# A change to a kernel

A Trainium2 kernel in raw Bass. Each change is traced through the code before it is run; then its result is given, and at the end why.

## The inputs

From the reference program:

~~~python
kernel_name = 'mk_prb_d2_jaxref_r4_8b3d3a'
~~~

The reference program's inputs, by name, type and shape:

~~~text
L0_attn_x: float32 [8, 1024, 256]
L0_attn_Wq: float32 [256, 256]
L0_attn_Wk: float32 [256, 256]
L0_attn_Wv: float32 [256, 256]
L0_attn_Wo: float32 [256, 256]
L0_ffn_W_gate: float32 [256, 8]
L0_ffn_b_gate: float32 [8]
L0_ffn_W1: float32 [8, 256, 256]
L0_ffn_b1: float32 [8, 256]
L0_ffn_W2: float32 [8, 256, 256]
L0_ffn_b2: float32 [8, 256]
L1_attn_Wq: float32 [256, 256]
L1_attn_Wk: float32 [256, 256]
L1_attn_Wv: float32 [256, 256]
L1_attn_Wo: float32 [256, 256]
L1_attn_bo: float32 [256]
L1_ffn_We: float32 [8, 256, 256]
L1_ffn_be: float32 [8, 256]
L1_ffn_Wg: float32 [256, 8]
L1_ffn_bg: float32 [8]
~~~

## The kernel

This version passes the check below. Parts that the changes do not touch are left out, as marked.

~~~python
from contextlib import ExitStack
import concourse.bass as bass
from concourse import mybir
F32 = mybir.dt.float32
BF16 = mybir.dt.bfloat16
I32 = mybir.dt.int32
ALU = mybir.AluOpType
ACT = mybir.ActivationFunctionType
AX_X = mybir.AxisListType.X
P = 128
BANK = 512
NB, T, D = 8, 1024, 256
H, DH = 16, 16
E = 8
GR = 16
EPS = 1e-5
TINY = 1e-12
LOWEST = -3.0e38
LAYERS = 2
NT = T // P
KD = D // P
GH = 4
NG = H // GH
HS = 32
VW = DH + 1
VROW = H * VW + HS - VW
CH = T // BANK
HT = NT // CH
NP = 2 * KD
STACK = 6 * DH
# ... lines 31 to 38 left out
NSETS = CH * NG
# ... lines 40 to 43 left out
def pieces_of(n):
    c = n // NG
    return [(j, t, a, min(a + BANK, (t + 1) * P)) for a in range(0, (c + 1) * BANK, BANK)
            for j in range(GH) for t in range(c * HT, (c + 1) * HT)]
PIECES = [(n, k) for n in range(NSETS) for k in range(len(pieces_of(n)))]
PER_STEP = len(PIECES) // NU
MAX0 = -10
TURN = [MAX0 + (max(i for i, (m, _) in enumerate(PIECES) if m == n) + 1) // PER_STEP for n in range(NSETS)]
assert len(PIECES) == PER_STEP * NU and all(a + 1 < b for a, b in zip(TURN, FIRST))
NTILE = 2 * T // P + E - 1
SLOTS = NTILE * P
# ... lines 55 to 80 stand in the diff
    return q if rest == 0 and 0 <= q < NR else None
def at_step(g, steps):
    keys = steps.items() if isinstance(steps, dict) else enumerate(steps)
    return [(k, run_at(g, d)) for k, d in keys if run_at(g, d) is not None]
def unit(g):
    q, u = divmod(g, NU)
    return (q, u) if 0 <= q < NR else None
# ... lines 88 to 93 left out
def tile_hidden(g):
    tile = tile_turned(g, 1)
    return tile if tile and layer(tile[0]) == 0 else None
def tile_out(g, later=0):
    for stage, of in ((1, 1), (2, 0)):
        tile = tile_turned(g, stage + later)
        if tile and layer(tile[0]) == of:
            return tile
    return None
def set_ended(g):
    return [(q, n) for n, q in at_step(g, [u + 2 for u in LAST])]
# ... lines 105 to 112 left out
DIAG_NO = {u: n for n, u in enumerate(u for u in range(NU) if is_diag(u))}
NDIAG = len(DIAG_NO)
MXRING, STRING = 3, 4
def uses():
    mx, st = {}, {}
    for g in range(BEGIN, NR * NU + END - NU):
        if tile_turned(g):
            st["tokens", *tile_turned(g)] = len(st)
        work = maxima_at(g)
        turns = at_step(g, TURN)
# ... lines 123 to 135 stand in the diff
                    mx["proj", q, c, n] = len(mx)
                for t, q in at_step(g, VALUES):
# ... lines 138 to 147 stand in the diff
        for _, q in at_step(g, [GATE_ROWS]):
            mx["pos", q] = len(mx)
            for c in range(CH):
                mx["gateT", q, c] = len(mx)
    return mx, st
MX, ST = uses()
def attention_moe_kernel(nc, A, out):
    ctx = ExitStack()
    with ctx:
        def sb(name, shape, dt=F32):
            return ctx.enter_context(nc.sbuf_tensor(name, shape, dt))
        def sem(name):
            return ctx.enter_context(nc.semaphore(name))
        wqk = [sb(f"wqk{l}", [P, 2, KD, D]) for l in range(LAYERS)]
        wvg = [sb(f"wvg{l}", [P, KD, D + E]) for l in range(LAYERS)]
        wo = [sb(f"wo{l}", [P, KD, D]) for l in range(LAYERS)]
        wbias = [sb(f"wbias{l}", [P, D]) for l in range(LAYERS)]
        bg = [sb(f"bg{l}", [P, E]) for l in range(LAYERS)]
# ... lines 166 to 169 left out
        ys = sb("ys", [P, YRING, D])
        yk = sb("yk", [P, GRING, D])
        x = sb("x", [P, 2, NT, D])
        xn = sb("xn", [P, NT, D])
        xnT = sb("xnT", [P, KD, T])
        parts = sb("parts", [P, KD, 2, 3, BANK], BF16)
        rest = sb("rest", [P, 2, BANK])
        k_first = sb("k_first", [P, NG, GH, BANK], BF16)
        k_second = sb("k_second", [P, 2, GH, BANK], BF16)
        qs = sb("qs", [P, NG, GH, BANK], BF16)
        v = sb("v", [P, 2, NT, VROW])
        probs = sb("probs", [P, 2, GH, BANK])
        oraw = sb("oraw", [P, BANK])
# ... lines 183 to 189 stand in the diff
        osum = sb("osum", [P, 2, HT, GH])
        stats = sb("stats", [P, NT, 6])
        mv = sb("mv", [P, NT, 2])
        rstd = sb("rstd", [P, NT])
# ... lines 194 to 200 stand in the diff
        gs = sb("gs", [P, NT, E])
        gtot = sb("gtot", [P, NT])
        ginv = sb("ginv", [P, NT])
        rank = graw
        gate = sb("gate", [P, NT, GR])
        cgt = sb("cgt", [P, NT, E, E])
        cge = sb("cge", [P, NT, E, E])
        earlier = sb("earlier", [P, E, E])
        before = sb("before", [P, P], BF16)
        ones = sb("ones", [P, P], BF16)
        steps = sb("steps", [P, E, NT])
        tile_no = sb("tile_no", [P, NTILE, E])
# ... lines 213 to 217 left out
        base = sb("base", [P, E])
# ... lines 219 to 227 left out
        w_dram = [nc.dram_tensor(f"w_tiles{l}", (E * P, n), F32, kind="Internal").ap()
                  for l, n in enumerate((W_ALL, KD * D))]
        xg_dram = [nc.dram_tensor(f"x_slots{c}", (SLOTS, D), F32, kind="Internal").ap() for c in range(2)]
# ... lines 231 to 236 left out
        w_attn = [sem(f"w_attn{l}") for l in range(LAYERS)]
        wqk_ready = sem("wqk_ready")
        w_packed = [sem(f"w_packed{l}") for l in range(LAYERS)]
        slots_clear = sem("slots_clear")
        cleared = sem("cleared")
        consts = sem("consts")
        x_loaded = [[sem(f"x_loaded{b}{c}") for c in range(CH)] for b in range(2)]
        x_stored = [[sem(f"x_stored{b}{c}") for c in range(CH)] for b in range(2)]
        stat_ready = sem("stat_ready")
        rstd_ready = sem("rstd_ready")
        xn_ready = sem("xn_ready")
        mx_full = sem("mx_full")
        mx_read = sem("mx_read")
# ... lines 250 to 267 left out
        combined = sem("combined")
        msplit_ready = sem("msplit_ready")
        mrow_loaded = sem("mrow_loaded")
        masked = sem("masked")
        probs_used = sem("probs_used")
        o_read = sem("o_read")
# ... lines 274 to 280 stand in the diff
        block = ctx.enter_context(nc.Block())
        PROGRAM = range(BEGIN, NR * NU + END - NU)
        def apart(eng):
            eng.sem_inc(waits_passed, 1)
# ... lines 285 to 293 left out
            def link(ins):
                count[0] += 1
                ins.then_inc(s, 1)
                eng.wait_ge(s, count[0])
# ... lines 298 to 303 left out
        def _(sp):
            def load(dst, src, s):
                sp.dma_start(dst, src).then_inc(s, 16)
            def load_attention(l):
                load(wqk_raw[l][:, 0], A["wk"][l].rearrange("(k p) n -> p k n", p=P), w_attn[l])
                load(wqk_raw[l][:, 1], A["wq"][l].rearrange("(k p) n -> p k n", p=P), w_attn[l])
                load(wvg[l][:], A["wvg"][l].rearrange("(k p) n -> p k n", p=P), w_attn[l])
                load(wo[l][:], A["wo"][l].rearrange("(k p) n -> p k n", p=P), w_attn[l])
                load(wbias[l][:], A["wbias"][l], w_attn[l])
                load(bg[l][:], A["bg"][l].partition_broadcast(P), w_attn[l])
            def x_rows(q, c):
                return x[:, q % 2, c * HT:(c + 1) * HT]
            def load_x(q, c):
                sp.dma_start(x_rows(q, c),
                             A["x"][batch(q)].rearrange("(c t p) d -> c p t d", p=P, c=CH)[c]).then_inc(x_loaded[q % 2][c], 16)
            def store_x(q, c):
                sp.wait_ge(mx_read, mx_done("y", q, 2 * c + 1))
                sp.wait_ge(combined, q * NPICK + (c + 1) * NPICK // CH)
                sp.dma_start(out[batch(q)].rearrange("(c t p) d -> c p t d", p=P, c=CH)[c],
                             x_rows(q, c)).then_inc(x_stored[q % 2][c], 16)
            def store_parts(q, c, tile):
                for m in range(2):
                    sp.wait_ge(parts_ready, parts_no(q, c, 2 * tile + m) + 1)
                    for half_tile in range(2):
                        rows = slice(half_tile * DH * GH, (half_tile + 1) * DH * GH)
                        sp.dma_start(qk_dram[q % 2, c, 2 * tile + half_tile, m].rearrange("a p t -> p a t"),
                                     parts[rows, tile, m]).then_inc(qk_stored[tile], 16)
            def load_stack(q, n, m, buf, s):
                c, g = n // NG, n % NG
                sp.wait_ge(qk_stored[g // 2], (q * CH + c + 1) * 64)
                src = qk_dram[q % 2, c, g, m].rearrange("a (d h) t -> (a d) (h t)", h=GH)
                row = 0
                for a, b in BLOCKS[m]:
                    rows = (b - a) * DH
                    sp.dma_start(buf[row:row + rows].rearrange("p h t -> p (h t)"),
                                 src[a * DH:b * DH]).then_inc(s, 16)
                    row += rows
            def scores_done(q, n):
                if q >= 0:
                    sp.wait_ge(st_read, st_done("unit", q, LAST[n], GH - 1))
# ... lines 344 to 353 left out
            def load_maxima(q, n):
                sp.wait_ge(mx_read, mx_done("turn", q, n))
                for a in range(MROWS):
                    row = qs[STACK + a:STACK + a + 1, n % NG].rearrange("p h (n q) -> p (h n) q", q=P)
                    sp.dma_start(row, mT[a * GH * HT:(a + 1) * GH * HT, :]).then_inc(mrow_loaded, 16)
            def load_tokens(q, t):
                m = tile_no_of(q, t)
                if t == 0:
                    sp.wait_ge(scattered, (q + 1) * NPICK * 16)
                if m >= XRING:
                    sp.wait_ge(st_full, st_done("tokens", *divmod(m - XRING, NTILE)))
                sp.dma_start(xg[:, m % XRING], xg_dram[q % 2][t * P:(t + 1) * P]).then_inc(xg_loaded[m % XRING], 16)
            def load_weights(q, t):
                m = tile_no_of(q, t)
                l = layer(q)
                if t == 0:
                    sp.wait_ge(experts_ready, q + 1)
                    sp.wait_ge(w_packed[l], 16 * (3 if l == 0 else 1) * E)
                if m >= WRING:
                    sp.wait_ge(st_full, st_done("out", *divmod(m - WRING, NTILE)))
                width = W_ALL if l == 0 else KD * D
                e = sp.value_load(expert[0:1, q % 2, t:t + 1], min_val=0, max_val=E - 1)
                sp.dma_start(wt[:, m % WRING, 0:width], w_dram[l][bass.ds(e * P, P)]).then_inc(wt_loaded[m % WRING], 16)
            def store_tile(q, t):
                m = tile_no_of(q, t)
                sp.wait_ge(st_read, st_done("out", q, t))
                sp.dma_start(y_dram[q % 2][t * P:(t + 1) * P], ys[:, m % YRING]).then_inc(y_stored[m % YRING], 16)
            def step(g):
                if tile_out(g, 1):
                    store_tile(*tile_out(g, 1))
                if tile_turned(g, -2):
# ... lines 385 to 391 stand in the diff
                        store_parts(q, c, n // 2)
                for n, q in at_step(g, LOAD_Q):
                    load_q(q, n)
                for n, q in at_step(g, LOAD_K):
                    load_k(q, n)
                for c, q in at_step(g, STORE):
                    if layer(q) == LAYERS - 1:
                        store_x(q, c)
                for c, q in at_step(g, LOAD_X):
                    if q >= 2 and layer(q) == 0:
                        sp.wait_ge(x_stored[q % 2][c], 16 * (batch(q) // 2))
                        load_x(q, c)
            for c in range(CH):
                load_x(0, c)
            load_attention(0)
            for c in range(CH):
# ... lines 408 to 417 stand in the diff
                for b in range(2):
                    sp.wait_ge(x_stored[b][c], 16 * (NB // 2))
        @block.gpsimd
        def _(pool):
            link = own_chain(pool, pool_done)
            def deviations(q, c):
                ts = slice(c * HT, (c + 1) * HT)
                pool.wait_ge(stat_ready, q * CH + c + 1)
                link(pool.tensor_scalar(rstd[:, ts], mv[:, ts, 1], EPS, None, ALU.add))
# ... lines 427 to 433 stand in the diff
                    in_=xn[:, a // 2], in_offset=None).then_inc(scattered, 16)
            def gather(q, a):
                m = q * NPICK + a
# ... lines 437 to 440 left out
                need(pool, combined, m - GRING + 1)
# ... lines 442 to 445 left out
            def causal(q, u):
                pool.wait_ge(st_read, st_done("unit", q, u, GH - 1))
                tri = probs[:, u % 2, :, 0:P]
                pool.affine_select(out=tri, in_=tri, compare_op=ALU.is_ge, fill=0.0, base=0,
                                   pattern=[[0, GH], [1, P]], channel_multiplier=-1).then_inc(masked, 1)
            def low_parts(q, c, n):
                pool.wait_ge(mid_ready, parts_no(q, c, n) + 1)
                m = 2 if n % 2 == 0 else 0
                pool.tensor_tensor(parts[:, n // 2, n % 2, m], rest[:, n % 2], parts[:, n // 2, n % 2, 1],
                                   ALU.subtract).then_inc(parts_ready, 1)
            def step(g):
                for c, q in at_step(g, DEVIATIONS):
                    deviations(q, c)
                if unit(g) and is_diag(unit(g)[1]):
                    causal(*unit(g))
                for (c, n), q in at_step(g - 1, PROJ):
                    low_parts(q, c, n)
                for a, q in at_step(g, SCATTER):
                    scatter(q, a)
# ... lines 465 to 522 stand in the diff
            def exponentials(q, u, j):
                w = unit_cols(u)[1]
                if j == 0:
                    need(act, probs_used, q * NU + u - 1)
                ps = full("unit", q, u, j)
                act.activation(probs[:, u % 2, j, 0:w], ps[:, 0:w], ACT.Exp, scale=DH ** -0.5).then_inc(st_read, 1)
# ... lines 529 to 541 left out
            def take_result(q, t):
# ... lines 543 to 546 left out
                act.activation(ys[:, m % YRING], ps[:, 0:D], ACT.Copy).then_inc(st_read, 1)
            def take_set(q, n):
                act.wait_ge(probs_used, q * NU + LAST[n] + 1)
                if (q, n) != (0, 0):
                    last = divmod(q * NSETS + n - 1, NSETS)
                    act.wait_ge(mx_full, mx_done("set", *last))
                act.activation(oraw[:], po[:], ACT.Copy).then_inc(o_read, 1)
            def take_x(q, c, k):
                ps = full("xT", q, c, k)
                act.activation(xnT[:, k, c * BANK:(c + 1) * BANK], ps[:], ACT.Copy).then_inc(st_read, 1)
# ... lines 557 to 562 left out
            def middle_parts(q, c, n):
                act.wait_ge(mx_read, mx_done("proj", q, c, n))
                act.activation(parts[:, n // 2, n % 2, 1], rest[:, n % 2], ACT.Copy).then_inc(mid_ready, 1)
            def take_values(q, t):
                if q == 0 and t == 0:
                    act.wait_ge(consts, 2)
# ... lines 569 to 575 left out
                act.activation(graw[:, t], ps[:, D:D + E], ACT.Copy).then_inc(st_read, 1)
            def take_output(q, c, k):
# ... lines 578 to 581 left out
                act.activation(attn[:, k], ps[:], ACT.Copy).then_inc(st_read, 1)
            def step(g):
                if tile_turned(g):
                    take_tokens(*tile_turned(g))
                if unit(g):
                    exponentials(*unit(g), 0)
                for q, n in set_ended(g):
                    take_set(q, n)
                if tile_hidden(g):
# ... lines 591 to 596 stand in the diff
                    high_parts(q, c, n)
                for t, q in at_step(g, VALUES):
# ... lines 599 to 606 stand in the diff
                    exponentials(*unit(g), 3)
                for _, q in at_step(g, [GATES + 1]):
                    if layer(q) == 1:
                        act.wait_ge(logits_ready, q // 4 * 2 + q % 2 + 1)
                        act.activation(graw[:], gs[:], ACT.Exp).then_inc(gexp_ready, 1)
# ... lines 612 to 619 stand in the diff
            def full(*key):
                dve.wait_ge(mx_full, MX[key] + 1)
                return pmx[MX[key] % MXRING]
            def statistics(q, c, half_chunk):
                ts = range(c * HT + half_chunk * 2, c * HT + half_chunk * 2 + 2)
                if half_chunk == 0:
# ... lines 626 to 631 stand in the diff
                link(ins)
                for t in ts:
                    ins = dve.bn_aggr(mv[:, t], stats[:, t])
                if half_chunk:
                    ins.then_inc(stat_ready, 1)
            def normalise(q, c, half_chunk):
                if half_chunk == 0:
                    dve.wait_ge(rstd_ready, q * CH + c + 1)
                    if q >= 1 and c == 0:
                        dve.wait_ge(scattered, q * NPICK * 16)
                for t in range(c * HT + half_chunk * 2, c * HT + half_chunk * 2 + 2):
                    dve.tensor_scalar(xn[:, t], x[:, q % 2, t], mv[:, t, 0:1], rstd[:, t:t + 1], ALU.subtract,
                                      ALU.mult).then_inc(xn_ready, 1)
            def maximum(q, n, k):
                j, t, a, b = pieces_of(n)[k]
                col = j * HT + t % HT
                if k == 0 and q * NSETS + n >= 2:
                    dve.wait_ge(msplit_ready, q * NSETS + n - 1)
                src = full("max", q, n, k)[:, 0:b - a]
                if b < (t + 1) * P:
                    dve.tensor_reduce(rmax0[:, col:col + 1], src, AX_X, ALU.max).then_inc(mx_read, 1)
                else:
                    if a:
                        dve.wait_ge(mx_read, mx_done("max", q, n, k - GH * HT))
                    dve.tensor_tensor_reduce(
                        out=src, in0=src, in1=mask[:, BANK - (b - a):BANK], op0=ALU.add,
                        op1=ALU.max, scale=1.0, scalar=rmax0[:, col:col + 1] if a else LOWEST,
                        accum_out=rmax[:, n % 2, col:col + 1]).then_inc(mx_read, 1)
            def gates(q, part):
                l = layer(q)
                tile_e = lambda a: a[:].unsqueeze(2).broadcast_to([P, NT, E])
                value, picked = gs[:], gate[:, :, 0:E]
# ... lines 664 to 669 stand in the diff
                elif part == 1 and l == 1:
                    link(dve.tensor_reduce(gtot[:], value, AX_X, ALU.max))
                elif part == 2 and l == 1:
                    dve.tensor_tensor(value, value, tile_e(gtot), ALU.subtract).then_inc(logits_ready, 1)
# ... lines 674 to 701 left out
                elif part == 13 and l == 1:
                    link(dve.reciprocal(ginv[:], gtot[:]))
                    dve.tensor_tensor(picked, picked, tile_e(ginv), ALU.mult).then_inc(gate_ready, 1)
                elif part == 14:
                    dve.wait_ge(mx_read, mx_done("pos", q))
# ... lines 707 to 740 left out
                elif part == 25:
                    dve.tensor_scalar(expert[:, q % 2, 0:NTILE], tsum[:], -1.0, None, ALU.add).then_inc(experts_ready, 1)
            def attention_output(q, n):
                g, c = n % NG, n // NG
                if n == NG:
                    dve.wait_ge(st_full, st_done("oT", q, 0, KD - 1))
                if n == 0 and q >= 1:
                    dve.wait_ge(st_full, st_done("oT", q - 1, CH - 1, KD - 1))
                src = full("set", q, n)[:].rearrange("p (t h d) -> p t h d", h=GH, d=HS)
                total = osum[:, n % 2]
                link(dve.tensor_scalar(total, src[:, :, :, DH], TINY, None, ALU.max))
                link(dve.reciprocal(total, total))
                dst = otok[:, :, g * GH * DH:(g + 1) * GH * DH]
                dve.tensor_tensor(dst.rearrange("p t (h d) -> p t h d", d=DH), src[:, :, :, 0:DH],
                                  total.unsqueeze(3).broadcast_to([P, HT, GH, DH]),
                                  ALU.mult).then_inc(mx_read, 1)
            def add_attention(q, b):
                if b == 2:
                    dve.wait_ge(combined, (q + 1) * NPICK)
                ps = full("y", q, b)
                rows = x[:, q % 2, 2 * b:2 * b + 2].rearrange("p t d -> p (t d)")
                dve.tensor_tensor(rows, ps[:], rows, ALU.add).then_inc(mx_read, 1)
            def combine(q, a):
                m = q * NPICK + a
                dve.wait_ge(gathered[m % GRING], 16 * (m // GRING + 1))
                if a == 0:
                    dve.wait_ge(mx_read, mx_done("y", q, 1))
                if a % 2:
                    dve.wait_ge(combined, m)
                row = x[:, q % 2, a // 2]
                dve.scalar_tensor_tensor(out=row, in0=yk[:, m % GRING], scalar=gpick[:, q % 2, a:a + 1],
                                         in1=row, op0=ALU.mult, op1=ALU.add).then_inc(combined, 1)
# ... lines 773 to 782 stand in the diff
                dve.tensor_copy(mT[:], ps[:].bitcast(BF16)[0:MROWS * GH * HT, 0:P]).then_inc(mx_read, 1)
            def split_projection(q, c, n):
                p = parts_no(q, c, n)
                dve.wait_ge(hi_ready, p + 1)
                need(dve, parts_ready, p - 1)
                m = 0 if n % 2 == 0 else 2
                dve.tensor_tensor(rest[:, n % 2], pmx[MX["proj", q, c, n] % MXRING][:],
                                  parts[:, n // 2, n % 2, m], ALU.subtract).then_inc(mx_read, 1)
            def take_places(q):
                ps = full("pos", q)
# ... lines 793 to 828 stand in the diff
                dve.wait_ge(w_attn[l], 96)
                for m in range(2):
                    for k in range(KD):
# ... lines 832 to 843 stand in the diff
            pe.wait_ge(consts, 1)
            def mx(*key):
                need(pe, mx_read, MX[key] - MXRING + 1)
                return pmx[MX[key] % MXRING]
            def st(*key):
                need(pe, st_read, ST[key] - STRING + 1)
                return pst[ST[key] % STRING]
            def scores(q, u, j):
# ... lines 852 to 857 stand in the diff
                keys = k_first[:, n % NG] if k < HT else k_second[:, n % 2]
                pe.matmul(ps[:, 0:w], keys[0:SROWS, j, k % HT * P:(k % HT + 1) * P],
                          qs[0:SROWS, n % NG, j, a:a + w], start=True, stop=True).then_inc(st_full, 1)
# ... lines 861 to 868 stand in the diff
                if k == GH * HT:
                    pe.wait_ge(k_second_loaded[n % 2], (2 * q + (n - NG) // 2 + 1) * 48)
                bk = mx("max", q, n, k)
                keys = k_first[:, n % NG] if a == 0 else k_second[:, n % 2]
                pe.matmul(bk[:, 0:b - a], qs[0:STACK, n % NG, j, t % HT * P:(t % HT + 1) * P],
                          keys[0:STACK, j, 0:b - a], start=True, stop=True).then_inc(mx_full, 1)
# ... lines 875 to 881 left out
            def hidden(q, t):
                m = tile_no_of(q, t)
                pe.wait_ge(wt_loaded[m % WRING], 16 * (m // WRING + 1))
                pe.wait_ge(st_read, st_done("tokens", q, t))
                ps = st("hidden", q, t)
                for j in range(KD):
                    for k in range(KD):
                        a = k * D + j * P
                        mm = pe.matmul(ps[:, j * P:(j + 1) * P], wt[:, m % WRING, a:a + P], xgT[:, m % 2, k],
                                       start=(k == 0), stop=(k == KD - 1))
                mm.then_inc(st_full, 1)
            def expert_out(q, t):
                m = tile_no_of(q, t)
                if layer(q) == 0:
                    pe.wait_ge(st_read, st_done("hidden", q, t))
# ... lines 897 to 906 left out
            def attend(q, u):
# ... lines 908 to 912 left out
                else:
                    pe.wait_ge(st_read, st_done("unit", q, u, GH - 1))
# ... lines 915 to 921 left out
            def turn(ps, src, k):
# ... lines 923 to 925 left out
            def turn_maxima(q, n):
                pe.wait_ge(msplit_ready, q * NSETS + n + 1)
                bk = mx("turn", q, n)
                pe.transpose(bk[:].bitcast(BF16)[0:MROWS * GH * HT, 0:P], mparts[:], identb[:]).then_inc(mx_full, 1)
            def turn_set(q, n):
                pe.wait_ge(o_read, q * NSETS + n + 1)
                bk = mx("set", q, n)
                for t in range(HT):
                    mm = pe.transpose(bk[:, t * P:(t + 1) * P], oraw[:, t * P:(t + 1) * P], ident[:])
                mm.then_inc(mx_full, 1)
            def turn_output(q, c):
                pe.wait_ge(mx_read, mx_done("set", q, (c + 1) * NG - 1))
                for k in range(KD):
                    turn(st("oT", q, c, k), otok, k)
            def project_output(q, b):
                c, l = b // 2, layer(q)
                pe.wait_ge(st_read, st_done("oT", q, c, KD - 1))
                pe.wait_ge(mx_read, mx_done("gateT", q, CH - 1))
                ps = mx("y", q, b)
# ... lines 945 to 951 stand in the diff
                                       wo[l][:, k], start=False, stop=(k == KD - 1), skip_group_check=True)
                mm.then_inc(mx_full, 1)
            def find_places(q):
                pe.wait_ge(picks_ready, q + 1)
                ps = mx("pos", q)
                pe.matmul(ps[:, 0:NT * E], before[:], picks[:].rearrange("p t e -> p (t e)"), start=True, stop=False,
# ... lines 958 to 980 left out
            def values(q, t):
                l = layer(q)
                if t == 0:
                    pe.wait_ge(w_attn[l], 96)
                pe.wait_ge(st_read, st_done("xT", q, t // HT, KD - 1))
# ... lines 986 to 990 left out
            def turn_x(q, c, k):
                pe.wait_ge(xn_ready, q * NT + (c + 1) * HT)
                if q >= 1 and c == 0 and k == 0:
                    pe.wait_ge(mx_full, mx_done("proj", q - 1, CH - 1, NP - 1))
                turn(st("xT", q, c, k), xn[:, c * HT:(c + 1) * HT], k)
            def step(g):
                work = maxima_at(g)
                if tile_turned(g):
                    turn_tokens(*tile_turned(g))
# ... lines 1000 to 1012 stand in the diff
                            project(q, c, n)
                        for t, q in at_step(g, VALUES):
# ... lines 1015 to 1026 stand in the diff
                    find_places(q)
                    for c in range(CH):
                        turn_gates(q, c)
            for g in PROGRAM:
                step(g)
def kernel(**inputs):
# ... lines 1033 to 1036 left out
    def biases(expert_bias, out_bias):
        rows = np.zeros((P, D), expert_bias.dtype)
# ... lines 1039 to 1054 left out
    arrays, A = {}, {}
    def declare(name, a):
        a = np.ascontiguousarray(a)
        arrays[f"in_{name}"] = a
        return nc.dram_tensor(f"in_{name}", a.shape, mybir.dt.from_np(a.dtype), kind="ExternalInput").ap()
    for name, a in data.items():
        A[name] = declare(name, a)
    for name, both in per_layer.items():
        A[name] = [declare(f"{name}{l}", a) for l, a in enumerate(both)]
# ... lines 1064 to 1067 left out
~~~

## The check

Each version is built for the chip and then run in the instruction-level simulator with its race detector on. The run must end, and the outputs must be finite and agree with the reference within bounds. A version can fail by a data race, a semaphore race, a deadlock, NaN or inf, wrong values, a read of memory that it has not written, or a refusal by the build. The simulator fills memory that was never written with NaN and refuses most reads of bytes that still belong to an earlier tile.

## Change 1, to the kernel above

~~~diff
--- before.py
+++ after.py
@@ -55,26 +55,27 @@
 XRING, WRING, YRING, GRING = 2, 3, 2, 8
 W_OUT, W_BIAS, W_ALL = KD * D, 2 * KD * D, 2 * KD * D + KD
 NPICK = 2 * NT
-STATS = {0: (-43, -42), 1: (-39, -38)}
-DEVIATIONS = {0: -41, 1: -37}
-NORMALISE = {0: (-40, -39), 1: (-36, -35)}
-XT = {(0, 0): -38, (0, 1): -37, (1, 0): -34, (1, 1): -33}
-VALUES = (-36, -35, -34, -33, -32, -31, -30, -29)
-GATES = -28
+STATS = {0: (-46, -45), 1: (-40, -39)}
+DEVIATIONS = {0: -44, 1: -38}
+NORMALISE = {0: (-43, -42), 1: (-37, -36)}
+XT = {(0, 0): -41, (0, 1): -40, (1, 0): -35, (1, 1): -34}
+VALUES = (-39, -38, -37, -36, -33, -32, -31, -30)
+GATES = -29
 GATE_PLACES = [0, 2, 3] + list(range(8, 19)) + list(range(24, 36))
 GATE_ROWS = GATES + 5
-SCATTER = tuple(-20 + a // 2 for a in range(NPICK))
-PROJ = {(0, 0): -27, (0, 1): -25, (0, 2): -23, (0, 3): -21, (1, 0): -19, (1, 1): -17, (1, 2): -15, (1, 3): -13}
+SCATTER = tuple(-21 + a // 2 for a in range(NPICK))
+PROJ = {(0, 0): -28, (0, 1): -26, (0, 2): -20, (0, 3): -18, (1, 0): -12, (1, 1): -10, (1, 2): -4, (1, 3): -2}
 LOAD_Q = (-19, -15, -8, 0, 4, 8, 12, 16)
-LOAD_K = (-19, -15, -8, 0, -8, 0, 24, 32)
-TILE0 = -9
+LOAD_K = (-19, -15, -8, 0, -6, 1, 24, 32)
+TILE0 = -11
 GATHER = tuple(38 + a // 2 for a in range(NPICK))
-COMBINE = tuple(a + 2 for a in GATHER)
-OT = (18, 50)
-Y = (20, 22, 51, 52)
-STORE = (48, 53)
-LOAD_X = (-46, -41)
+COMBINE = tuple(a + 3 for a in GATHER)
+OT = (17, 49)
+Y = (21, 29, 50, 51)
+STORE = (46, 52)
+LOAD_X = (-48, -42)
 END = max(STORE) + 1
+PACK0, ATTENTION1, ORDER, PACK1 = -40, 1, (-35, 10), 4
 BEGIN = min(STATS[0])
 def run_at(g, d):
     q, rest = divmod(g - d, NU)
@@ -123,13 +124,7 @@
         for j in range(GH):
             for q, n, k in work[j:j + 1]:
                 mx["max", q, n, k] = len(mx)
-            if unit(g):
-                st["unit", *unit(g), j] = len(st)
-            if j == 0 and tile_hidden(g):
-                st["hidden", *tile_hidden(g)] = len(st)
-            if j == 1:
-                for n, q in turns:
-                    mx["turn", q, n] = len(mx)
+            if j == 2:
                 for (c, k), q in at_step(g, XT):
                     st["xT", q, c, k] = len(st)
                 for (c, n), q in at_step(g, PROJ):
@@ -138,10 +133,17 @@
                     st["v", q, t] = len(st)
                 for b, q in at_step(g, Y):
                     mx["y", q, b] = len(mx)
-            if j == 2 and tile_out(g):
+            if j == 3 and tile_out(g):
                 st["out", *tile_out(g)] = len(st)
-        for q, n in set_ended(g):
-            mx["set", q, n] = len(mx)
+            if unit(g):
+                st["unit", *unit(g), j] = len(st)
+            if j == 0 and tile_hidden(g):
+                st["hidden", *tile_hidden(g)] = len(st)
+            if j == 2:
+                for q, n in set_ended(g):
+                    mx["set", q, n] = len(mx)
+        for n, q in turns:
+            mx["turn", q, n] = len(mx)
         for c, q in at_step(g, OT):
             for k in range(KD):
                 st["oT", q, c, k] = len(st)
@@ -183,7 +185,7 @@
         otok = sb("otok", [P, HT, D])
         attn = sb("attn", [P, KD, BANK])
         wqk_raw = [m[:].rearrange("p a b -> p (a b)").rearrange("p (m k n) -> p m k n", m=2, k=KD) for m in (attn, otok)]
-        gateT = sb("gateT", [P, 2, T])
+        gateT = sb("gateT", [GR, 2, T])
         mask = sb("mask", [P, BANK], BF16)
         ident = sb("ident", [P, P])
         identb = sb("identb", [P, P], BF16)
@@ -194,7 +196,7 @@
         half = sb("half", [P, NT])
         rmax = sb("rmax", [P, 2, GH * HT])
         rmax0 = sb("rmax0", [P, GH * HT])
-        mrest = sb("mrest", [P, GH * HT])
+        scratch = sb("scratch", [P, 1])
         mparts = sb("mparts", [P, MROWS * GH * HT], BF16)
         mT = sb("mT", [MROWS * GH * HT, P], BF16)
         graw = sb("graw", [P, NT, E])
@@ -274,7 +276,6 @@
         hi_ready = sem("hi_ready")
         mid_ready = sem("mid_ready")
         waits_passed = sem("waits_passed")
-        mask_clear = sem("mask_clear")
         k_ones = sem("k_ones")
         dve_done = sem("dve_done")
         pool_done = sem("pool_done")
@@ -385,7 +386,7 @@
                     load_tokens(*tile_turned(g, -2))
                 if tile_turned(g, -1):
                     load_weights(*tile_turned(g, -1))
-                for n, q in at_step(g, TURN):
+                for n, q in at_step(g - 1, TURN):
                     load_maxima(q, n)
                 for (c, n), q in at_step(g - 2, PROJ):
                     if n % 2:
@@ -408,10 +409,8 @@
                 load_x(1, c)
             sp.wait_ge(cleared, 1)
             for c in range(2):
-                for a, b in ((0, NTILE // 2), (NTILE // 2, NTILE)):
-                    sp.dma_start(xg_dram[c].rearrange("(p r) d -> p r d", p=P)[:, a:b],
-                                 probs[:].rearrange("p a h t -> p (a h t)")[:, 0:(b - a) * D].rearrange(
-                                     "p (r d) -> p r d", d=D)).then_inc(slots_clear, 16)
+                sp.dma_start(xg_dram[c].rearrange("(p r) d -> p r d", p=P),
+                             ys[:, 0].unsqueeze(1).broadcast_to([P, NTILE, D])).then_inc(slots_clear, 16)
             for g in PROGRAM:
                 step(g)
             for c in range(CH):
@@ -427,7 +426,7 @@
                 pool.tensor_tensor(rstd[:, ts], rstd[:, ts], half[:, 0:HT], ALU.pow).then_inc(rstd_ready, 1)
             def scatter(q, a):
                 if a == 0:
-                    pool.wait_ge(slots_clear, 2 * 2 * 16)
+                    pool.wait_ge(slots_clear, 2 * 16)
                     pool.wait_ge(slots_ready, q + 1)
                 pool.indirect_dma_start(
                     out=xg_dram[q % 2], out_offset=bass.IndirectOffsetOnAxis(ap=slot[:, q % 2, a:a + 1], axis=0),
@@ -465,58 +464,60 @@
                 for a, q in at_step(g, GATHER):
                     gather(q, a)
             pool.memset(half[:], -0.5)
-            pool.memset(mask[:], 0.0).then_inc(mask_clear, 1)
+            pool.memset(ys[:, 0], 0.0).then_inc(cleared, 1)
             for m in (ident, identb):
                 link(pool.memset(m[:], 0.0))
             link(pool.affine_select(out=ident[:], in_=ident[:], compare_op=ALU.not_equal, fill=1.0, base=0,
                                     pattern=[[-1, P]], channel_multiplier=1))
             pool.affine_select(out=identb[:], in_=identb[:], compare_op=ALU.not_equal, fill=1.0, base=0,
                                pattern=[[-1, P]], channel_multiplier=1).then_inc(consts, 1)
-            pool.memset(probs[:], 0.0).then_inc(cleared, 1)
-            for m in (v, gateT, gate, earlier, before):
+            for b in range(2):
+                pool.memset(v[:, b, :, H * VW:VROW], 0.0)
+                sums_col = v[:, b, :, 0:H * VW].rearrange("p t (h d) -> p t h d", d=VW)[:, :, :, DH:VW]
+                pool.memset(sums_col, 1.0)
+            for m in (mask, gate, earlier, before):
                 link(pool.memset(m[:], 0.0))
-            pool.wait_ge(mask_clear, 1)
             tri = mask[:, BANK - P:BANK]
-            link(pool.affine_select(out=tri, in_=tri, compare_op=ALU.is_ge, fill=LOWEST, base=0,
-                                    pattern=[[-1, P]], channel_multiplier=1))
-            link(pool.affine_select(out=earlier[:], in_=earlier[:], compare_op=ALU.is_ge, fill=1.0, base=0,
-                                    pattern=[[-1, E], [1, E]], channel_multiplier=0))
-            link(pool.affine_select(out=before[:], in_=before[:], compare_op=ALU.is_ge, fill=1.0, base=0,
-                                    pattern=[[-1, P]], channel_multiplier=1))
-            link(pool.memset(ones[:], 1.0))
-            link(pool.iota(steps[:], pattern=[[0, E], [P, NT]], base=0, channel_multiplier=0,
-                           allow_small_or_imprecise_dtypes=True))
-            link(pool.iota(tile_no[:], pattern=[[1, NTILE], [0, E]], base=0, channel_multiplier=0,
-                           allow_small_or_imprecise_dtypes=True))
-            for b in range(2):
-                sums_col = v[:, b, :, 0:H * VW].rearrange("p t (h d) -> p t h d", d=VW)[:, :, :, DH:VW]
-                link(pool.memset(sums_col, 1.0))
-            pool.memset(gate[:, :, E:E + 1], 1.0).then_inc(consts, 1)
+            pool.affine_select(out=tri, in_=tri, compare_op=ALU.is_ge, fill=LOWEST, base=0,
+                               pattern=[[-1, P]], channel_multiplier=1)
+            pool.affine_select(out=earlier[:], in_=earlier[:], compare_op=ALU.is_ge, fill=1.0, base=0,
+                               pattern=[[-1, E], [1, E]], channel_multiplier=0)
+            pool.affine_select(out=before[:], in_=before[:], compare_op=ALU.is_ge, fill=1.0, base=0,
+                               pattern=[[-1, P]], channel_multiplier=1)
+            pool.memset(ones[:], 1.0)
+            pool.iota(steps[:], pattern=[[0, E], [P, NT]], base=0, channel_multiplier=0,
+                      allow_small_or_imprecise_dtypes=True)
+            pool.iota(tile_no[:], pattern=[[1, NTILE], [0, E]], base=0, channel_multiplier=0,
+                      allow_small_or_imprecise_dtypes=True)
+            link(pool.memset(gate[:, :, E:E + 1], 1.0))
+            pool.sem_inc(consts, 1)
             for g in PROGRAM:
                 step(g)
+                if g == DEVIATIONS[1]:
+                    pool.wait_ge(rstd_ready, CH)
+                    link(pool.memset(k_first[STACK:P], 1.0))
+                    pool.memset(k_second[STACK:P], 1.0).then_inc(k_ones, 1)
+                    pool.wait_ge(k_ones, 1)
         @block.scalar
         def _(act):
-            act.wait_ge(consts, 1)
             load = lambda dst, src, s: act.dma_start(dst, src).then_inc(s, 16)
-            def load_experts(l):
-                for e in range(E):
-                    rows = slice(e * P, (e + 1) * P)
-                    if l == 0:
-                        for m, w in enumerate((A["w1"], A["w2"])):
-                            load(w_dram[0][rows, m * W_OUT:(m + 1) * W_OUT].rearrange("p (k n) -> p k n", k=KD),
-                                 w[e].rearrange("(k p) n -> p k n", p=P), w_packed[0])
-                        load(w_dram[0][rows, W_BIAS:W_ALL], A["b1"][:, e], w_packed[0])
-                    else:
-                        load(w_dram[1][rows].rearrange("p (k n) -> p k n", k=KD),
-                             A["we"][e].rearrange("(k p) n -> p k n", p=P), w_packed[1])
-            load_experts(0)
-            load(wqk_raw[1][:, 0], A["wk"][1].rearrange("(k p) n -> p k n", p=P), w_attn[1])
-            load(wqk_raw[1][:, 1], A["wq"][1].rearrange("(k p) n -> p k n", p=P), w_attn[1])
-            load(wvg[1][:], A["wvg"][1].rearrange("(k p) n -> p k n", p=P), w_attn[1])
-            load(wo[1][:], A["wo"][1].rearrange("(k p) n -> p k n", p=P), w_attn[1])
-            load(wbias[1][:], A["wbias"][1], w_attn[1])
-            load(bg[1][:], A["bg"][1].partition_broadcast(P), w_attn[1])
-            load_experts(1)
+            def pack_expert(l, e):
+                rows = slice(e * P, (e + 1) * P)
+                if l == 0:
+                    for m, w in enumerate((A["w1"], A["w2"])):
+                        load(w_dram[0][rows, m * W_OUT:(m + 1) * W_OUT].rearrange("p (k n) -> p k n", k=KD),
+                             w[e].rearrange("(k p) n -> p k n", p=P), w_packed[0])
+                    load(w_dram[0][rows, W_BIAS:W_ALL], A["b1"][:, e], w_packed[0])
+                else:
+                    load(w_dram[1][rows].rearrange("p (k n) -> p k n", k=KD),
+                         A["we"][e].rearrange("(k p) n -> p k n", p=P), w_packed[1])
+            def load_attention():
+                load(wqk_raw[1][:, 0], A["wk"][1].rearrange("(k p) n -> p k n", p=P), w_attn[1])
+                load(wqk_raw[1][:, 1], A["wq"][1].rearrange("(k p) n -> p k n", p=P), w_attn[1])
+                load(wvg[1][:], A["wvg"][1].rearrange("(k p) n -> p k n", p=P), w_attn[1])
+                load(wo[1][:], A["wo"][1].rearrange("(k p) n -> p k n", p=P), w_attn[1])
+                load(wbias[1][:], A["wbias"][1], w_attn[1])
+                load(bg[1][:], A["bg"][1].partition_broadcast(P), w_attn[1])
             def full(*key):
                 act.wait_ge(st_full, ST[key] + 1)
                 return pst[ST[key] % STRING]
@@ -591,6 +592,8 @@
                     take_hidden(*tile_hidden(g))
                 if unit(g):
                     exponentials(*unit(g), 1)
+                for (c, n), q in at_step(g - 1, PROJ):
+                    middle_parts(q, c, n)
                 for (c, k), q in at_step(g, XT):
                     take_x(q, c, k)
                 for (c, n), q in at_step(g, PROJ):
@@ -599,8 +602,6 @@
                     take_values(q, t)
                 if unit(g):
                     exponentials(*unit(g), 2)
-                for (c, n), q in at_step(g - 1, PROJ):
-                    middle_parts(q, c, n)
                 if tile_out(g):
                     take_result(*tile_out(g))
                 if unit(g):
@@ -612,8 +613,16 @@
                 for c, q in at_step(g, OT):
                     for k in range(KD):
                         take_output(q, c, k)
+            act.wait_ge(consts, 1)
+            act.activation(scratch[:], half[:, 0:1], ACT.Exp)
             for g in PROGRAM:
                 step(g)
+                if 0 <= g - PACK0 < E:
+                    pack_expert(0, g - PACK0)
+                if g == ATTENTION1:
+                    load_attention()
+                if 0 <= g - PACK1 < E:
+                    pack_expert(1, g - PACK1)
         @block.vector
         def _(dve):
             link = own_chain(dve, dve_done)
@@ -626,6 +635,8 @@
                     if layer(q) == 0:
                         dve.wait_ge(x_loaded[q % 2][c], 16 * (batch(q) // 2 + 1))
                     elif c == 0:
+                        dve.wait_ge(combined, (q - 2) * NPICK + NPICK // CH)
+                    else:
                         dve.wait_ge(mx_read, mx_done("y", q - 2, 2 * CH - 1))
                 for t in ts:
                     ins = dve.bn_stats(stats[:, t], x[:, q % 2, t])
@@ -664,6 +675,8 @@
                 other = value.unsqueeze(2).broadcast_to([P, NT, E, E])
                 own = value.unsqueeze(3).broadcast_to([P, NT, E, E])
                 if part == 0:
+                    if q == 0:
+                        dve.wait_ge(consts, 2)
                     dve.wait_ge(st_read, st_done("v", q, NT - 1))
                     dve.wait_ge(w_attn[l], 96)
                     link(dve.tensor_tensor(value, graw[:], bg[l][:].unsqueeze(1).broadcast_to([P, NT, E]), ALU.add))
@@ -773,10 +786,9 @@
             def split_maxima(q, n):
                 dve.wait_ge(mx_read, mx_done("max", q, n, len(pieces_of(n)) - 1))
                 m = GH * HT
-                link(dve.tensor_scalar(mrest[:], rmax[:, n % 2], -1.0, None, ALU.mult))
-                link(dve.tensor_copy(mparts[:, 0:m], mrest[:]))
-                link(dve.tensor_tensor(mrest[:], mrest[:], mparts[:, 0:m], ALU.subtract))
-                dve.tensor_copy(mparts[:, m:2 * m], mrest[:]).then_inc(msplit_ready, 1)
+                link(dve.tensor_scalar(mparts[:, 0:m], rmax[:, n % 2], -1.0, None, ALU.mult))
+                dve.scalar_tensor_tensor(out=mparts[:, m:2 * m], in0=rmax[:, n % 2], scalar=-1.0, in1=mparts[:, 0:m],
+                                         op0=ALU.mult, op1=ALU.subtract).then_inc(msplit_ready, 1)
             def turn_maxima(q, n):
                 ps = full("turn", q, n)
                 need(dve, mrow_loaded, (q * NSETS + n) * 32)
@@ -793,36 +805,35 @@
                 dve.tensor_copy(place[:].rearrange("p t e -> p (t e)"), ps[:, 0:(NT + 1) * E]).then_inc(mx_read, 1)
                 for c in range(CH):
                     ps = full("gateT", q, c)
-                    dve.tensor_copy(gateT[0:GR, q % 2, c * BANK:(c + 1) * BANK], ps[0:GR, :]).then_inc(mx_read, 1)
+                    dve.tensor_copy(gateT[:, q % 2, c * BANK:(c + 1) * BANK], ps[0:GR, :]).then_inc(mx_read, 1)
             def step(g):
                 work = maxima_at(g)
-                turns = at_step(g, TURN)
-                for n, q in turns:
+                for n, q in at_step(g, TURN):
                     split_maxima(q, n)
                 for m in range(4):
                     for piece in work[m:m + 1]:
                         maximum(*piece)
                     if m == 1:
-                        for n, q in turns:
-                            turn_maxima(q, n)
                         for c in range(CH):
                             for a, q in at_step(g, STATS[c]):
                                 statistics(q, c, a)
                             for a, q in at_step(g, NORMALISE[c]):
                                 normalise(q, c, a)
-                        for (c, n), q in at_step(g, PROJ):
-                            split_projection(q, c, n)
-                        for b, q in at_step(g, Y):
-                            add_attention(q, b)
+                        for a, q in at_step(g, COMBINE):
+                            combine(q, a)
                     for part, place_at in enumerate(GATE_PLACES):
                         for q in [run_at(g, GATES + place_at // 4)]:
                             if q is not None and place_at % 4 == m:
                                 gates(q, part)
                     if m == 2:
-                        for a, q in at_step(g, COMBINE):
-                            combine(q, a)
-                for q, n in set_ended(g):
-                    attention_output(q, n)
+                        for (c, n), q in at_step(g, PROJ):
+                            split_projection(q, c, n)
+                        for b, q in at_step(g, Y):
+                            add_attention(q, b)
+                        for q, n in set_ended(g):
+                            attention_output(q, n)
+                for n, q in at_step(g, TURN):
+                    turn_maxima(q, n)
                 for _, q in at_step(g, [GATE_ROWS]):
                     take_places(q)
             def order_weights(l):
@@ -832,12 +843,9 @@
                         ins = dve.tensor_copy(wqk[l][:, m, k].rearrange("p (g d h) -> p g d h", d=DH, h=GH),
                                               wqk_raw[l][:, m, k].rearrange("p (g h d) -> p g d h", d=DH, h=GH))
                 ins.then_inc(wqk_ready, 1)
-            dve.memset(k_first[STACK:P], 1.0)
-            dve.memset(k_second[STACK:P], 1.0).then_inc(k_ones, 1)
-            dve.wait_ge(consts, 2)
             for g in PROGRAM:
-                if g in (STATS[1][1], 0):
-                    order_weights(0 if g else 1)
+                if g in ORDER:
+                    order_weights(ORDER.index(g))
                 step(g)
         @block.tensor
         def _(pe):
@@ -852,6 +860,8 @@
                 n, k = UNITS[u]
                 a, w = unit_cols(u)
                 a %= BANK
+                if (q, u, j) == (0, 0, 0):
+                    pe.wait_ge(k_ones, 1)
                 if j == 0 and k == 0:
                     pe.wait_ge(mrow_loaded, (q * NSETS + n + 1) * 32)
                 ps = st("unit", q, u, j)
@@ -861,8 +871,6 @@
             def maxima(q, n, k):
                 j, t, a, b = pieces_of(n)[k]
                 if k == 0:
-                    if q == 0 and n == 0:
-                        pe.wait_ge(k_ones, 1)
                     pe.wait_ge(q_loaded[n % NG], (q * CH + n // NG + 1) * 48)
                     if n < NG:
                         pe.wait_ge(k_first_loaded[n], (q + 1) * 48)
@@ -945,7 +953,7 @@
                 for t in range(2):
                     tile = 2 * b + t
                     local = tile - c * HT
-                    pe.matmul(ps[:, t * D:(t + 1) * D], gateT[:, q % 2, tile * P:(tile + 1) * P], wbias[l][:],
+                    pe.matmul(ps[:, t * D:(t + 1) * D], gateT[:, q % 2, tile * P:(tile + 1) * P], wbias[l][0:GR],
                               start=(t == 0), stop=False, skip_group_check=True)
                     for k in range(KD):
                         mm = pe.matmul(ps[:, t * D:(t + 1) * D], attn[:, k, local * P:(local + 1) * P],
@@ -1000,13 +1008,7 @@
                 for j in range(GH):
                     for piece in work[j:j + 1]:
                         maxima(*piece)
-                    if unit(g):
-                        scores(*unit(g), j)
-                    if j == 0 and tile_hidden(g):
-                        hidden(*tile_hidden(g))
-                    if j == 1:
-                        for n, q in at_step(g, TURN):
-                            turn_maxima(q, n)
+                    if j == 2:
                         for (c, k), q in at_step(g, XT):
                             turn_x(q, c, k)
                         for (c, n), q in at_step(g, PROJ):
@@ -1015,12 +1017,19 @@
                             values(q, t)
                         for b, q in at_step(g, Y):
                             project_output(q, b)
-                    if j == 2 and tile_out(g):
+                    if j == 3 and tile_out(g):
                         expert_out(*tile_out(g))
+                    if unit(g):
+                        scores(*unit(g), j)
+                    if j == 0 and tile_hidden(g):
+                        hidden(*tile_hidden(g))
+                    if j == 2:
+                        for q, n in set_ended(g):
+                            turn_set(q, n)
+                for n, q in at_step(g, TURN):
+                    turn_maxima(q, n)
                 if unit(g - 1):
                     attend(*unit(g - 1))
-                for q, n in set_ended(g):
-                    turn_set(q, n)
                 for c, q in at_step(g, OT):
                     turn_output(q, c)
                 for _, q in at_step(g, [GATE_ROWS]):
~~~

### Trace

1. Hunks in order.
 - Constants: STATS, DEVIATIONS, NORMALISE, XT, VALUES, GATES, PROJ, LOAD_K, TILE0, COMBINE, OT, Y, STORE and LOAD_X move. PACK0, ATTENTION1, ORDER and PACK1 are new.
 - `uses()`: ring order of the `mx` and `st` keys changes.
 - `gateT` shrinks to [GR, 2, T].
 - `mrest` goes, `scratch` [P,1] comes, and `mask_clear` goes.
 - SP: `load_maxima` is one step later; the slot clearing reads `ys[:, 0]`, with one DMA per buffer.
 - Pool: `slots_clear` threshold becomes 32; the preamble is reordered with most `link` calls gone; `k_first`/`k_second` ones are set at g = -38.
 - ACT: weight loads move from the preamble into the loop; `middle_parts` moves earlier; a dummy Exp is added.
 - DVE: new waits in `statistics` and `gates`; `split_maxima` has two instructions; step order changes; `order_weights` runs at g in ORDER.
 - PE: `k_ones` wait moves to `scores`; `wbias[l][0:GR]`; step order follows `uses()`.

2. What is the step geometry? Lines 40 to 43 are left out, but the printed lines pin it. `pieces_of` gives 16 pieces for each of sets 0..3 and 32 for each of 4..7, 192 in all. The step serves `work[j:j+1]` for four j, so PER_STEP is 4 and NU is 48. `LOAD_Q` gives 4, 8, 12, 16 for sets 4..7, which reuse the `qs` slots of sets 0..3, and OT is (17, 49), following `set_ended` at `u + 2`. That matches LAST = 3, 7, 11, 15 for the first four sets and 47 for the last. TURN[0] = -10 + 16//4 = -6.

3. Ring order. In `uses()`, for each j: maxima; at j == 2 xT, proj, v, y; at j == 3 out; unit; hidden at j == 0; set at j == 2; then turn, oT, pos, gateT. PE's step issues in that same order. DVE takes a proj, then y, then set at m == 2, then turn after the loop. ACT does unit 0, hidden, unit 1, then xT/proj/v, unit 2, out, unit 3. These agree: on PE `out` precedes unit j = 3 and xT precedes unit 2.

4. Slot clearing. `pool.memset(ys[:, 0], 0.0).then_inc(cleared, 1)` is followed by SP's `wait_ge(cleared, 1)`. Two DMAs add 32, which matches `wait_ge(slots_clear, 2 * 16)`. Does `take_result` overwrite `ys[:, 0]` before the DMA has read it? Tile 0 needs `load_tokens`, which waits on `scattered`, which follows `slots_clear`. Closed by that chain. The destination has 128 * 23 rows and the source broadcast is 23 rows of D per partition, so the shapes match.

5. Pool preamble. `v`'s tail columns and its sum columns are disjoint. The `affine_select` calls on `tri`, `earlier` and `before` follow linked memsets of the same bytes. Is `consts` = 2 sound with those calls unlinked? The Trainium skill's GPSIMD page says each core starts the next instruction only after its share of the current one, and that an instruction completes when all eight cores are done. So completion of the linked `gate` memset implies that the earlier ones are complete. The loop body's `gate` zeroing is linked before column E is set.

6. Readers of those constants. DVE first needs them after `gates` part 0, g = -29, where `dve.wait_ge(consts, 2)` stands; `maximum` starts at g = -10, later on DVE. ACT waits in `take_values`. PE reads `before` only after `picks_ready`. The dummy Exp reads `half`, written before the `consts` = 1 increment.

7. `k_ones`. Pool writes partitions 96..127 at g = -38, after deviations(0, 1) has raised `rstd_ready` to 2. `maxima` reads `0:STACK`, 96 rows, so it does not touch them. `scores` reads `0:SROWS` and waits at (0, 0, 0). Closed.

8. `gateT` with 16 partitions: the copy source is `ps[0:GR, :]`, and matmul contracts 16 rows of both operands. Legal, starting at partition 0. `split_maxima` has SBUF operands at partition 0; the bf16 high part is linked before it is read.

9. Expert packing. PACK0 runs at g = -40..-33, giving 24 DMAs, 384 on `w_packed[0]`. SP's wait for 16 * 3 * 8 = 384 is met at g about -12. PACK1 at 4..11 gives 8 * 16 = 128, needed only by layer 1. No cycle is seen.

10. Attention weights of layer 1. `wqk_raw` is built `for m in (attn, otok)`, so `wqk_raw[1]` is the storage of `otok`. ACT issues `load(wqk_raw[1][:, 0], ...)` and `[:, 1]` after step g = 1. Each fills half of the 1024 floats per partition, 128 x 1024 x 4 bytes together. DVE consumes them in `order_weights(1)`, called before step g = 10 as `ORDER.index(10)` is 1, after `dve.wait_ge(w_attn[l], 96)`.
 Who else writes `otok` between? `attention_output` writes `dst = otok[:, :, g * GH * DH:(g + 1) * GH * DH]`. For (q, n) = (0, 0), `set_ended` fires at LAST[0] + 2 = 5. So at g = 5 DVE writes `otok[:, :, 0:64]`, and at g = 9 columns 64:128, both before g = 10.

11. Does anything order that write with the load? The waits in `attention_output` are `n == NG` and `n == 0 and q >= 1`; neither applies for q = 0, n = 0. It then waits `mx_full` for the set, from PE's `turn_set`, which waits `o_read` from ACT's `take_set` at g = 5. ACT has issued the DMA by then, but issuing is not landing: the Trainium skill's DMA page says the ordering available is the completion semaphore. `w_attn[1]` is not waited on by anyone before g = 10, since layer 1 values start at q = 2. The DMA write and the DVE write to the same `otok` bytes are unordered.
 The old code ran `order_weights(1)` before step 0, with its wait, ahead of g = 5. That cover is gone.

12. Consequence. Whichever lands last, one result is lost: if DVE writes last, `order_weights(1)` copies attention output into `wqk[1]`; if the DMA lands last, the attention output for batch 0 is destroyed. Values would be wrong too, but the unordered pair is met at g = 5, before any output.

13. Remaining places. `statistics` for layer 1: c = 0 waits `combined` at half of q - 2's picks, c = 1 waits the last `y`; DVE's earlier own additions to x stay ahead of it. `load_maxima` at g = -5 is before unit 0 at g = 0. `attn` holds layer 0's raw weights until g = -35, and is first written by `take_output` at g = 17, so that half is clean.

14. Weighing: the only fault found is the `otok` alias. It holds on every schedule, since no semaphore links the layer 1 load to the g = 5 write. The race detector should report it before the wrong values show. Forecast: a data race on `otok`.

Verdict before the run: it fails with a data race (chance of passing: 4 in 100).

### Result

The version failed with a data race.

~~~text
RaceCondition: Single-core race (core 0)
WRITE(otok) without proper synchronization with prior op WRITE(otok) that updates w_attn1 to 16, but this WRITE only waited on w_attn1 >= 0. The prior op is SDMA packets on HWDGE queue of Activation (qActDynamicHW) engines 0,1,2,3,4,5,6,7,8,9,10,11,12,13,14,15 (#24 on engine 0).
Prior Instruction I-13420 : ACT DMACopy out=[dt.float32@otok_set:[[1024, 128], [256, 2], [1, 256]]] in=[dt.float32@in_wk1_set:[[256, 128], [32768, 2], [1, 256]]] queue=qActDynamicHW mode=Copy oob_is_err=True cce_op=AluOpType.bypass single_packet=False ant_dge_precooked=True  update:S[w_attn1]+=16
Current Instruction I-24823 : DVE TensorTensor wait:S[dve_done]>=26 out=[dt.float32@otok_set:[[1024, 128], [256, 4], [1, 64]]] in=[dt.float32@pmx2_set:[[512, 128], [32, 16], [1, 16]], dt.float32@osum_set:[[32, 128], [1, 16], [0, 16]]] op=AluOpType.mult  update:S[mx_read]++1
~~~

## Trying a fix

Steps 10 to 12 found it: I-13420 is the ACT load of `wk1` into `wqk_raw[1]`, which is `otok`, and I-24823 is the DVE `attention_output` multiply at g = 5. The first wait for 96 on `w_attn[1]` stands at g = 10. That wait and copy must precede g = 5 but follow the issue after g = 1.

~~~diff
--- before.py
+++ after.py
@@ -76,5 +76,5 @@
 LOAD_X = (-48, -42)
 END = max(STORE) + 1
-PACK0, ATTENTION1, ORDER, PACK1 = -40, 1, (-35, 10), 4
+PACK0, ATTENTION1, ORDER, PACK1 = -40, 1, (-35, 4), 4
 BEGIN = min(STATS[0])
 def run_at(g, d):
~~~

Before step 4 DVE waits for all six layer 1 loads and copies both raw halves out of `otok`; the first `attention_output` write follows at g = 5, behind its own `link` waits on `dve_done`, which come after the copies and cover them, so both overwrites are ordered. ACT issues the loads after step 1, which needs nothing from DVE's step 4, so no cycle is seen. Semaphore counts and space stay the same. The main risk is a later fault that the early stop hid; the moved Y, COMBINE and layer 1 statistics waits look consistent. Chance of passing: 84 in 100.

The patched version passed the check.

The run confirms that waiting and copying before step 4 clears the reported pair, and the check reported no second fault; the patched version was not run on a chip. It cures the fault and keeps the late load. Given up is slack: the load has the steps between 1 and 4, not 10, before DVE waits. The other borrowed buffer, `attn`, is consumed before step -35. The other hunks were not tested alone.

## Why change 1 failed

The deciding rule is the one on the Trainium skill's DMA page: only the full completion semaphore shows that a DMA's data has landed. A buffer lent to such a load stays lent until its reader has waited and read.

In the passing kernel the alias of `otok` was the same, but `order_weights(1)`, with its wait for 96, ran before step 0. A chip would be harmed (not run): landing early does not help, because the attention output then overwrites weights not yet reordered.

The trace in hindsight. The forecast of the trace was right, and steps 10 and 11 decided it; both hold. Step 1's list of moved constants leaves out `SCATTER`. Step 2 infers NU = 48 and LAST[0] = 3 from printed uses, since their definitions are left out; the g = 5 of the trace and of the fix rests on that value of LAST[0]. Likewise, step 9's "about -12" rests on `tile_turned`, also left out. Step 13's remark that `attn` is clean fits the run of the patched version, which reported nothing there. The two value outcomes of step 12 were not run.

To carry over. When a load into a borrowed buffer or its consumer moves, list every access by the buffer's main user that may fall between the new issue and the new consumer.
